# A change to a kernel

A Trainium2 kernel in raw Bass. Each change is traced through the code before it is run; then its result is given, and at the end why.

## The inputs

From the reference program:

~~~python
kernel_name = 'mk_adaln_attn_ffn_d1_seqx_r8_f5a783'
~~~

The reference program's inputs, by name, type and shape:

~~~text
x: float32 [32, 32, 512]
itok_Bx16_0_63: int32 [32, 16]
itok_B_207_1644: int32 [32]
itok_B_14_62: int32 [32]
L0_cond_Wq: float32 [4096, 512]
L0_cond_Wk: float32 [1024, 512]
L0_cond_Wv: float32 [1024, 512]
L0_cond_Wo: float32 [512, 4096]
L0_cond_q_norm_w: float32 [128]
L0_cond_k_norm_w: float32 [128]
L0_cond_k_cache: float32 [64, 32, 8, 128]
L0_cond_v_cache: float32 [64, 32, 8, 128]
L0_attn_Lambda_ri: float32 [64, 2]
L0_attn_p_ri: float32 [64, 2]
L0_attn_q_ri: float32 [64, 2]
L0_attn_Vc_ri: float32 [64, 64, 2]
L0_attn_Ct_ri: float32 [1, 64, 2]
L0_attn_Bp: float32 [64, 1]
L0_attn_D: float32 [1]
L0_attn_log_step: float32 [1]
L0_cond2_W: float32 [512, 512]
L0_cond2_b: float32 [512]
L0_cond2_lora_A: float32 [64, 512, 16]
L0_cond2_lora_B: float32 [64, 512, 16]
L0_ffn_W: float32 [512, 512]
L0_ffn_b: float32 [512]
L0_ffn_Wq: float32 [256, 512]
L0_ffn_Wk: float32 [256, 512]
L0_ffn_A: float32 [8, 16, 512]
L0_ffn_Bm: float32 [8, 512, 16]
~~~

## The kernel

This version passes the check below. Parts that the changes do not touch are left out, as marked.

~~~python
from contextlib import ExitStack
import numpy as np
import concourse.bass as bass
from concourse import mybir
F32 = mybir.dt.float32
F32R = mybir.dt.float32r
I32 = mybir.dt.int32
ALU = mybir.AluOpType
ACT = mybir.ActivationFunctionType
AX = mybir.AxisListType
ds = bass.ds
P = 128
BATCH, SEQ, HID = 32, 32, 512
D, HQ, HK = 128, 32, 8
PAGES, PSIZE, NPP = 64, 32, 16
LC = NPP * PSIZE
LK = LC + SEQ
PRING = 4
HALVES = 2
HB = BATCH // HALVES
HT = HB * SEQ
TILES = HT // P
KC = HID // P
GU = 4
UNITS = HK // GU
NS = GU - 1
NSB = UNITS * NS
SLOTS = 4
NSTATE = 64
RANK, NLORA = 16, 64
EXPERTS, DK = 8, 32
GRP = P // RANK
NGRP = HB // GRP
BLOCKS = 24
PROJ = 12 * TILES
KU = 2 * TILES
NQK = 10 * TILES
LAG = 6
STEPS = HB * HK
QUADS = STEPS // GU
BIG = 2.0 ** 100
MAGIC = 12582912.0
TWO_PI = 2.0 * np.pi
# ... lines 44 to 46 left out
PI_LO = 3.14159250
EPS = 1e-6
SCALE = 1.0 / float(np.sqrt(D))
LORA_SCALING = 2.0
IN_RANGE = "the block table names pages of the cache"
SPLIT = 9
CONST_PARTS = [("ident", P), ("iota", LC), ("invf", D // 2), ("seqpos", 1), ("lmask", GRP * SEQ),
               ("opr", 4), ("opi", 4), ("omr", 4), ("omi", 4)]
CONST_AT = {}
# ... lines 56 to 59 left out
NCONST = _at
def w_count(n):
    return 16 * (BLOCKS // SLOTS - (n % SLOTS == 0))
def w_landed(n):
    return 16 * (n // SLOTS + (n % SLOTS != 0))
# ... lines 65 to 67 left out
    def put(name, a):
        c[:, CONST_AT[name][0]:CONST_AT[name][1]] = a
# ... lines 70 to 84 left out
def build(nc, xT_d, w_d, amat_d, bmT_d, kpages_d, vpages_d, lA_d, lB_d, rows_d, vcT_d, bp_d, dls_d,
          norm_d, bias_d, table_d, lens_d, lens_td, ids_d, const_d, dft_d, out_d):
    kn_d = nc.dram_tensor("k_new", (BATCH, UNITS, D, GU * SEQ), F32, kind="Internal").ap()
    vn_d = nc.dram_tensor("v_new", (BATCH, GU * SEQ, UNITS * D), F32, kind="Internal").ap()
    kp_t = nc.dram_tensor("conv_kernel", (2 * HID,), F32, kind="Internal")
    kp_d = kp_t.ap()
    with ExitStack() as ctx:
        def sb(name, shape, dt=F32):
            return ctx.enter_context(nc.sbuf_tensor(name, shape, dt))
        def sem(name):
            return ctx.enter_context(nc.semaphore(name))
        PS = ctx.enter_context(nc.psum_tensor("PS", [P, 8 * 512], F32))
        def bank(n):
            return PS[:, 512 * n:512 * (n + 1)]
        KSZ, VSZ = (NPP + 1) * HK * PSIZE, 4 * HK * D + UNITS * D
        KVSZ = 18944
        with nc.sbuf_tensor("qo_parts", [P, HB * HQ * SEQ], F32R) as qo_parts, \
                nc.sbuf_tensor("ring_parts", [P, SLOTS * KC * 512], F32R) as ring_parts, \
                nc.sbuf_tensor("kv_parts", [P, KVSZ], F32R) as kv_parts:
# ... lines 104 to 135 left out
        def con(name):
            a, b = CONST_AT[name]
            return consts[:, a:b]
        ident = con("ident")
        oT = qo[:, :].rearrange("p (b n t) -> p b n t", b=HB, n=HQ)
        oT_lo = qo_parts[:, :].rearrange("p (b n t) -> p b n t", b=HB, n=HQ)
        def slot_lo(n):
            return ring_parts[:, n * 2048:(n + 1) * 2048].rearrange("p (c n) -> p c n", c=KC)
        def slot(n):
            return ring[:, n * 2048:(n + 1) * 2048].rearrange("p (c n) -> p c n", c=KC)
        def prob(n):
            at = 2 * 2048 + (n - 1) * LK
            return prob0[:, :] if n == 0 else ring[:, at:at + LK]
        prob_new = ring[:, 2 * 2048 + 3 * LK:2 * 2048 + 3 * LK + UNITS * P].rearrange("p (u x) -> p u x", u=UNITS)
        def kbuf(u):
            return kv[:, u * KSZ:(u + 1) * KSZ].rearrange("p (j g t) -> p j g t", g=HK, t=PSIZE)
        def kbuf_lo(u):
            return kv_parts[:, u * KSZ:(u + 1) * KSZ].rearrange("p (j g t) -> p j g t", g=HK, t=PSIZE)
        def vbuf(u):
            at = 2 * KSZ + u * VSZ
            return kv[:, at:at + 4 * HK * D].rearrange("p (c n) -> p c n", c=4)
        def vnew(u):
            at = 2 * KSZ + u * VSZ + 4 * HK * D
            return kv[:, at:at + UNITS * D]
# ... lines 160 to 171 left out
        def v_stage(col, m):
            return stage[:, m % 2, :] if col else first_stage[:, m, :]
# ... lines 174 to 180 left out
        def part(at, n):
            return qo[:, at:at + n]
        uT = [mask[:, 0, 0:LC], mask[:, 1, 0:LC], probT[:, 0, :], probT[:, 1, :]]
        x1T = part(2048, 2048).rearrange("p (c n) -> p c n", c=KC)
# ... lines 185 to 188 left out
        cond_hi = kv_parts[:, 9216:11264].rearrange("p (c n) -> p c n", c=KC)
        x1_hi = kv_parts[:, 11264:13312].rearrange("p (c n) -> p c n", c=KC)
        x1_lo = [k_hi[:, 0, 0:512], k_hi[:, 1, 0:512],
                 q_hi[:, :, :].rearrange("p u x -> p (u x)")[:, 0:512],
                 q_lo[:, :, :].rearrange("p u x -> p (u x)")[:, 0:512]]
# ... lines 194 to 202 left out
        def scratch(n):
            free[0] += n
            return kv[:, free[0] - n:free[0]]
# ... lines 206 to 221 left out
        S = scratch(32).rearrange("p (r v c) -> p r v c", r=2, v=4)
# ... lines 223 to 226 left out
        NANG = TILES * D // 2
# ... lines 228 to 237 left out
        w_in = [sem(f"w_in{n}") for n in range(SLOTS)]
# ... lines 239 to 259 left out
        chi_ready = sem("chi_ready")
        clo_ready = sem("clo_ready")
        x1hi_ready = sem("x1hi_ready")
        x1lo_ready = sem("x1lo_ready")
# ... lines 264 to 335 left out
        sp_past, pool_past, dve_past = sem("sp_past"), sem("pool_past"), sem("dve_past")
# ... lines 337 to 339 left out
        NMISC = 3 + 2 + 4
        @block.sync
        def _(sp):
# ... lines 343 to 345 left out
            def load_w(h, n, i=0):
                if n < 4:
                    sp.wait_ge(w_free, h * (BLOCKS // 2) + n + 1)
                elif n < 16:
                    sp.wait_ge(proj_ready, h * PROJ + i * (4 * TILES) + (n - 3) * TILES)
                else:
                    sp.wait_ge(w_free, h * (BLOCKS // 2) + n - 11)
                if n == 20:
                    sp.wait_ge(kp_out, 16)
                    src = bass.AP(kp_t, 1, [[1, P], [P, KC], [1, HID]])
                    sp.dma_start(slot(n % SLOTS), src).then_inc(w_in[n % SLOTS], 16)
                    return
                m = n if n < 20 else n - 1
                src = w_d[ds(i * SLOTS + m, 1), :, :].rearrange("a p n -> (a p) n")
                sp.dma_start(ring[:, (n % SLOTS) * 2048:(n % SLOTS + 1) * 2048], src)\
                    .then_inc(w_in[n % SLOTS], 16)
            def load_first(h):
                if h:
                    sp.wait_ge(w_free, h * (BLOCKS // 2) + 1)
                for c in range(KC):
                    rows = slice(c * P, (c + 1) * P)
                    sp.dma_start(xA[:, c, :], xT_d[rows, h * HT:(h + 1) * HT]).then_inc(x_in[c], 16)
                    sp.dma_start(slot(0)[:, c, :], w_d[0, :, c * 512:(c + 1) * 512]).then_inc(w_first_in[c], 16)
                    if not h and c == 1:
                        for r in range(4):
# ... lines 371 to 382 left out
            with sp.Fori(0, HALVES) as h:
# ... lines 384 to 390 left out
                def page_registers(b):
                    _, pages = nc.values_load_multi_w_load_instructions(
                        table[0:1, ds(b * NPP, NPP)], engines=(mybir.EngineType.SP,),
                        min_val=0, max_val=PAGES - 1, skip_runtime_bounds_check_because=IN_RANGE)
                    return pages
                def load_key_pages(par, pages, first, last):
                    for j in range(first, last):
                        sp.dma_start(kbuf(par)[:, j, :, :].rearrange("p g t -> p (g t)"),
                                     kpages_d[ds(pages[j], 1), :, :].rearrange("a p n -> (a p) n"))\
                            .then_inc(k_in[par], 16)
                def load_new_keys(b, par):
                    sp.dma_start(kbuf(par)[:, NPP, :, :].rearrange("p (u g) t -> p u (g t)", u=UNITS),
                                 kn_d[ds(h * HB + b, 1), :, :, :].rearrange("a u p n -> p (a u) n"))\
                        .then_inc(k_in[par], 16)
                def load_new_values(b, par, landed):
                    sp.dma_start(vnew(par),
                                 vn_d[ds(h * HB + b, 1), :, :].rearrange("o (t a) n -> (o a) t n", a=GU))\
                        .then_inc(landed, 16)
                value_order = [4 * c + a for c in range(4) for a in (0, 2, 1, 3)]
                def load_value_page(par, j, page):
                    sp.dma_start(vbuf(par)[32 * (j % 4):32 * (j % 4) + 32, j // 4, :],
                                 vpages_d[ds(page, 1), :, :].rearrange("a p n -> (a p) n"))\
                        .then_inc(v_in[par], 16)
                def load_kv(b, par):
                    pages = page_registers(b)
                    sp.wait_ge(k_free, h * HB + b - 1)
                    load_key_pages(par, pages, 0, NPP)
                    sp.wait_ge(v_free, h * (HB - 1) + b - 1)
                    for j in value_order:
                        load_value_page(par, j, pages[j])
# ... lines 421 to 457 left out
                                      bass.AP(rows_d.tensor, 0, [[0, P], [1, 6 * NSTATE]])),
                                     (svec[:, 7, :], bass.AP(rows_d.tensor, 6 * NSTATE, [[0, P], [1, NSTATE]])),
                                     (svec[:, 9, :], bass.AP(rows_d.tensor, 7 * NSTATE, [[0, P], [1, NSTATE]]))]:
                        sp.dma_start(dst, src).then_inc(space_in, 16)
                load_w(h, 15)
                sp.wait_ge(new_turned, QUADS * (h + 1))
                sp.sem_inc(sp_past, 1)
                load_w(h, 14)
                sp.wait_ge(o_done, QUADS * (h + 1))
                sp.sem_inc(sp_past, 1)
                with sp.If(h < 1):
                    sp.dma_start(dft.rearrange("p r c n -> p (r c n)"), dft_d).then_inc(dft_in, 16)
                sp.dma_start(xD, xT_d[:, ds(h * HT, HT)].rearrange("(c p) t -> p c t", p=P))\
                    .then_inc(last_in, 16)
                sp.dma_start(amat.rearrange("p c n -> p (c n)"), amat_d).then_inc(last_in, 16)
                sp.dma_start(bmT, bmT_d).then_inc(last_in, 16)
                for b in range(HB):
                    which = sp.value_load(ids[0:1, ds(h * HB + b, 1)], min_val=0, max_val=NLORA - 1)
                    sp.dma_start(lA[:, b, :, :].rearrange("p c r -> p (c r)"),
                                 lA_d[ds(which, 1), :, :].rearrange("a p n -> (a p) n"))\
                        .then_inc(lora_in, 16)
                    sp.dma_start(lB[(b % GRP) * RANK:(b % GRP + 1) * RANK, b // GRP, :],
                                 lB_d[ds(which, 1), :, :].rearrange("a r n -> (a r) n"))\
                        .then_inc(lora_in, 16)
                for n in range(16, BLOCKS):
                    if n == 20:
                        with sp.If(h < 1):
                            sp.wait_ge(krow_ready, 3)
                            sp.dma_start(kp_d.rearrange("(a n) -> a n", a=1), krow).then_inc(kp_out, 16)
                    load_w(h, n)
                with sp.If(h < 1):
                    sp.dma_start(table[:, :], table_d[:, HB * NPP:]).then_inc(table_in, 16)
                    load_first(1)
                    for n in range(1, 3):
                        load_w(1, n)
                for o in range(KC):
                    sp.wait_ge(out_ready, KC * (h + 1) + o + 1)
                    sp.dma_start(out_d[o * P:(o + 1) * P, ds(h * HT, HT)], outT[:, o, :]).then_inc(out_done, 16)
                with sp.If(h < 1):
                    load_w(1, 3)
                sp.wait_ge(out_done, 16 * KC * (h + 1))
                sp.sem_inc(half_free, 1)
            sp.wait_ge(out_done, 16 * KC * HALVES)
        @block.gpsimd
        def _(pool):
            def lower_of(h, n, c, i=0):
                pool.wait_ge(bhi_ready, h * PROJ + i * (4 * KC) + n * KC + c + 1)
                pool.sem_inc(pool_past, 1)
                nc.gpsimd.tensor_tensor(slot_lo(n % SLOTS)[:, c, :], slot(n % SLOTS)[:, c, :],
                                        block_hi[:, (n % 2) * KC + c, :], ALU.subtract)\
                    .then_inc(blo_ready, 1)
            for c in range(KC):
                lower_of(0, 0, c)
            with pool.Fori(0, HALVES) as h:
                def lower(n, c, i=0):
                    lower_of(h, n, c, i)
                for c in range(KC):
                    lower(1, c)
                for n in range(KU):
                    lower(2 + n // TILES, n % TILES)
                with pool.Fori(0, 2) as i:
                    for n in range(4 * TILES):
                        lower(4 + n // TILES, n % TILES, i)
                def scale_probs(b, g, early=False):
                    u, a = g // GU, g % GU
                    pool.wait_ge(rinv_ready, h * STEPS + b * HK + g + 1)
                    if a == 0 and not early:
                        pool.wait_ge(new_turned, h * QUADS + b * UNITS + u - 1)
                    pool.sem_inc(pool_past, 1)
                    main, new = prob(g % PRING)[:, 0:LC], prob(g % PRING)[:, LC:LK]
                    nc.gpsimd.tensor_scalar(prob_new[:, u, a * SEQ:(a + 1) * SEQ], new, rinv[:, g:g + 1], 1.0,
                                            ALU.mult, ALU.mult).then_inc(new_scaled, 1)
                    nc.gpsimd.tensor_scalar(main, main, rinv[:, g:g + 1], 1.0, ALU.mult, ALU.mult)\
                        .then_inc(p_ready, 1)
                def lower_key(b, par, g):
                    e = g // GU * NS + g % GU
                    pool.wait_ge(khi_ready, (h * HB + b) * NSB + e + 1)
                    pool.sem_inc(pool_past, 1)
                    nc.gpsimd.tensor_tensor(
                        kbuf_lo(par)[:, :, g, :], kbuf(par)[:, :, g, :],
                        k_hi[:, e % 2, :].rearrange("p (j t) -> p j t", t=PSIZE), ALU.subtract)\
                        .then_inc(klo_ready, 1)
                def lower_keys(b, par, first, last=False):
                    if first:
                        lower_key(b, par, 0)
                    for g in range(HK):
                        if g % GU == NS and g < HK - 1:
                            lower_key(b, par, g + 1)
                        elif g == HK - 1 and not last:
                            lower_key(b + 1, 1 - par, 0)
                        elif 0 < g % GU < NS:
                            lower_key(b, par, g)
                        if g >= 2:
                            scale_probs(b, g - 2, first)
                        elif not first:
                            scale_probs(b - 1, g - 2 + HK)
                lower_keys(0, 0, True)
                with pool.Fori(0, HB // 2 - 1) as bb:
                    lower_keys(bb * 2 + 1, 1, False)
                    lower_keys(bb * 2 + 2, 0, False)
                lower_keys(HB - 1, 1, False, True)
                for g in range(HK - 2, HK):
                    scale_probs(HB - 1, g)
                for head in range(HQ):
                    n, a = head // 4, head % 4
                    pool.wait_ge(whi_ready, h * HQ + head + 1)
                    pool.sem_inc(pool_past, 1)
                    nc.gpsimd.tensor_tensor(slot_lo(n % SLOTS)[:, a, :], slot(n % SLOTS)[:, a, :],
                                            whi[:, a, :], ALU.subtract).then_inc(wlo_ready, 1)
                for c in range(KC):
                    pool.wait_ge(chi_ready, h * KC + c + 1)
                    pool.sem_inc(pool_past, 1)
                    nc.gpsimd.tensor_tensor(slot_lo(1)[:, c, :], slot(1)[:, c, :], cond_hi[:, c, :], ALU.subtract)\
                        .then_inc(clo_ready, 1)
                for n in range(2 * KC):
                    pool.wait_ge(lhi_ready, h * (2 * KC) + n + 1)
                    pool.sem_inc(pool_past, 1)
                    nc.gpsimd.tensor_tensor(slot_lo(2 + n // KC)[:, n % KC, :], slot(2 + n // KC)[:, n % KC, :],
                                            last_hi[:, n // KC, n % KC, :], ALU.subtract)\
                        .then_inc(llo_ready, 1)
                with pool.If(h < 1):
                    for c in range(KC):
                        lower_of(1, 0, c)
        @block.scalar
        def _(act):
            for dst, src in [(consts[:, :], const_d),
                             (lens_bi[:, :], bass.AP(lens_d.tensor, 0, [[0, P], [1, BATCH]])),
                             (normw[:, :, :].rearrange("p a n -> p (a n)"),
                              bass.AP(norm_d.tensor, 0, [[0, P], [1, 2 * D]]))]:
                act.dma_start(dst, src).then_inc(misc_in, 16)
            act.wait_ge(warm_ready, 1)
            nc.scalar.activation(warm[:, 1:2], warm[:, 0:1], ACT.Copy).then_inc(warmed, 1)
            def upper_first(h):
                for c in range(KC):
                    act.wait_ge(x_in[c], 16 * (h + 1))
                    nc.scalar.activation(x_hi[:, c, :], xA[:, c, :], ACT.Copy).then_inc(xhi_ready, 1)
                    act.wait_ge(w_first_in[c], 16 * (h + 1))
                    nc.scalar.activation(block_hi[:, c, :], slot(0)[:, c, :], ACT.Copy).then_inc(bhi_ready, 1)
            upper_first(0)
            with act.Fori(0, HALVES) as h:
                def upper(n, c, i=0):
                    if c == 0:
                        act.wait_ge(w_in[n % SLOTS], h * w_count(n) + i * 16 + w_landed(n))
                        if n >= 2:
                            act.wait_ge(proj_ready, h * PROJ + i * (4 * TILES) + (n - 1) * TILES)
                    nc.scalar.activation(block_hi[:, (n % 2) * KC + c, :], slot(n % SLOTS)[:, c, :], ACT.Copy)\
                        .then_inc(bhi_ready, 1)
                def keep_v(col, m):
                    unit = m if col == 0 else TILES + NQK + m
                    act.wait_ge(proj_ready, h * PROJ + unit + 1)
                    if col == 0:
                        pass
                    elif m < 2:
                        act.wait_ge(kn_out[m % 2], 8 * KU * (h + 1))
                    else:
                        act.wait_ge(vn_out[m % 2], h * (8 * KU) + 48)
                    nc.scalar.activation(v_stage(col, m), bank(m if col == 1 and m < 2 else 4 + m), ACT.Copy)\
                        .then_inc(v_read, 1)
                def send_v(m):
                    act.wait_ge(v_read, h * (2 * TILES) + TILES + m + 1)
                    act.dma_start(vn_d[ds(h * HB + 4 * m, 4), :, D:2 * D]
                                  .rearrange("b (t a) d -> (b t) a d", a=GU),
                                  v_stage(1, m).rearrange("p (a d) -> p a d", a=GU))\
                        .then_inc(vn_out[m % 2], 16)
# ... lines 622 to 637 left out
                def root(n, dst, src):
                    act.wait_ge(var_ready, 3 * h + n + 1)
                    nc.scalar.activation(dst, src, ACT.Sqrt).then_inc(root_ready, 1)
                def store_k(n):
# ... lines 642 to 644 left out
                    nc.scalar.activation(
                        stage[:, n % 2, :].rearrange("p (b a t) -> p b a t", b=4, a=4),
                        bank(4 + n % 2).rearrange("p (a b t) -> p b a t", a=4, b=4),
                        ACT.Copy).then_inc(turn_read, 1)
                    act.wait_ge(turn_read, h * NQK + n + 1)
                    act.dma_start(kn_d[ds(h * HB + (n % TILES) * 4, 4), n // TILES, :, :]
# ... lines 651 to 653 left out
                def keep_q(n, i=0):
                    q = n - KU
                    act.wait_ge(turned, h * NQK + i * (4 * TILES) + n + 1)
                    m, blk = q % TILES, q // TILES
                    dst = qo[:, m * 4096:(m + 1) * 4096].rearrange("p (b g x) -> p b g x", b=4, g=HK)
                    dst = dst[:, :, i * 4 + blk, :].rearrange("p b (a t) -> p b a t", a=4)
                    nc.scalar.activation(dst, bank(4 + n % 2).rearrange("p (a b t) -> p b a t", a=4, b=4),
                                         ACT.Copy).then_inc(turn_read, 1)
                for c in range(KC):
                    upper(1, c)
# ... lines 664 to 699 left out
                def upper_q(u, at):
                    nc.scalar.activation(q_hi[:, u, :], qo[:, ds(at, NS * D)], ACT.Copy).then_inc(qhi_ready, 1)
                    nc.scalar.activation(q_now[:, u, :], qo[:, ds(at + NS * D, D)], ACT.Copy).then_inc(q_copied, 1)
                def upper_keys(b, par, g):
                    if g == 0:
                        act.wait_ge(k_in[par], h * (136 * HB) + (b - par) * 136 + 272)
                    e = g // GU * NS + g % GU
                    nc.scalar.activation(k_hi[:, e % 2, :].rearrange("p (j t) -> p j t", t=PSIZE),
                                         kbuf(par)[:, :, g, :], ACT.Copy).then_inc(khi_ready, 1)
                def mask_of(b, par):
                    nc.scalar.activation(rq[:, par, :], rowscale[:, ds(b * HK, HK)], ACT.Copy).then_inc(mask_ready, 1)
                    nc.scalar.activation(mask[:, par, 0:LC], con("iota"), ACT.Relu,
                                         bias=lens_b[:, ds(h * HB + b, 1)]).then_inc(mask_ready, 1)
                def spread_new(b, u):
                    act.wait_ge(new_turned, h * QUADS + b * UNITS + u + 1)
                    if isinstance(b, int) and b == 0 and u == 0:
                        act.wait_ge(spread_clear, h + 1)
                    else:
                        act.wait_ge(o_done, h * QUADS + b * UNITS + u)
                    act.sem_inc(act_past, 1)
                    for a in range(GU):
                        rows = slice(a * SEQ, (a + 1) * SEQ)
                        nc.scalar.activation(spread[rows, a * P:(a + 1) * P], PS[rows, 2560:2688], ACT.Copy)\
                            .then_inc(spread_ready, 1)
                def keep_o(b, u):
                    act.wait_ge(o_done, h * QUADS + b * UNITS + u + 1)
                    act.sem_inc(act_past, 1)
                    nc.scalar.activation(qo[:, ds(b * (HQ * SEQ) + u * GU * D, GU * D)], bank(6 + u), ACT.Copy)\
                        .then_inc(ot_read, 1)
                def load_new_keys(b, par):
                    act.wait_ge(k_free, h * HB + b - 1)
                    act.sem_inc(act_past, 1)
                    act.dma_start(kbuf(par)[:, NPP, :, :].rearrange("p (u g) t -> p u (g t)", u=UNITS),
                                  kn_d[ds(h * HB + b, 1), :, :, :].rearrange("a u p n -> p (a u) n"))\
                        .then_inc(k_in[par], 16)
                def load_new_values(b, par):
                    act.wait_ge(v_free, h * (HB - 1) + b - 1)
                    act.sem_inc(act_past, 1)
                    act.dma_start(vnew(par),
                                  vn_d[ds(h * HB + b, 1), :, :].rearrange("o (t a) n -> (o a) t n", a=GU))\
                        .then_inc(v_in[par], 16)
                def step(b, par, g, first, last=False):
# ... lines 742 to 758 left out
                    if g % GU == 0 and g < HK:
                        nb, u = (b, 1) if g == 0 else ((b + 1) % HB, 0)
                        upper_q(u, nb * (HQ * SEQ) + u * GU * D)
                    if g % GU == 2 and not (first and g < GU):
                        spread_new(b if g > GU else b - 1, int(g < GU))
# ... lines 764 to 801 left out
                def upper_w(head):
                    n, a = head // 4, head % 4
                    if a == 0:
                        act.wait_ge(w_in[n % SLOTS], h * w_count(n) + w_landed(12 + n))
                    if head >= 4:
                        act.wait_ge(parts_used, h * HQ + head - 2)
                    nc.scalar.activation(whi[:, a, :], slot(n % SLOTS)[:, a, :], ACT.Copy)\
                        .then_inc(whi_ready, 1)
                def upper_o(head):
                    if head == 0:
                        act.wait_ge(ot_read, QUADS * (h + 1) - 1)
                    if head == HQ // 2:
                        act.wait_ge(ot_read, QUADS * (h + 1))
                    nc.scalar.activation(ohi[:, head % 4, :].rearrange("p (b t) -> p b t", b=HB),
                                         oT[:, :, head, :], ACT.Copy).then_inc(ohi_ready, 1)
                upper_w(0)
                upper_w(1)
                keep_o(HB - 1, 0)
                upper_o(0)
                spread_new(HB - 1, 1)
                upper_o(1)
                keep_o(HB - 1, 1)
                for head in range(HQ):
                    if head >= 2:
                        upper_w(head)
                        upper_o(head)
                    if head == 7:
                        with act.If(h < 1):
                            act.wait_ge(bvec_ready, 1)
                            for v in range(2):
                                nc.scalar.activation(svec[:, 6 + 2 * v, :], bank(7)[:, v * NSTATE:(v + 1) * NSTATE],
                                                     ACT.Copy).then_inc(bvec_copied, 1)
                for c in (3, 2):
                    act.wait_ge(u_ready, 4 * h + KC - c)
                    nc.scalar.activation(uT[c], bank(c), ACT.Copy).then_inc(u_act, 1)
                act.wait_ge(u_ready, 4 * h + 4)
                act.wait_ge(w_in[1], h * 96 + 96)
                for c in range(KC):
                    nc.scalar.activation(cond_hi[:, c, :], slot(1)[:, c, :], ACT.Copy).then_inc(chi_ready, 1)
                def upper_last(b, c):
                    act.wait_ge(w_in[2 + b], h * 96 + 96)
                    nc.scalar.activation(last_hi[:, b, c, :], slot(2 + b)[:, c, :], ACT.Copy).then_inc(lhi_ready, 1)
                for t in range(KC):
                    act.wait_ge(x1_ready, 4 * h + t + 1)
                    nc.scalar.activation(x1_hi[:, t, :], x1T[:, t, :], ACT.Copy).then_inc(x1hi_ready, 1)
                for n in range(2 * KC):
                    upper_last(n // KC, n % KC)
                for c in range(KC):
                    act.wait_ge(z_ready, 4 * h + c + 1)
                    nc.scalar.activation(zT[:, c, :], bank(1 + c), ACT.Identity, bias=bias[:, c:c + 1])\
                        .then_inc(z_read, 1)
                    act.wait_ge(z_read, 4 * h + c + 1)
                    nc.scalar.activation(z_hi[:, c, :], zT[:, c, :], ACT.Copy).then_inc(zhi_ready, 1)
                with act.If(h < 1):
                    upper_first(1)
                for m in range(TILES):
                    act.wait_ge(qk_ready, 4 * h + m + 1)
                    nc.scalar.activation(qf[:, m, :], PS[:, 2560 + (m % 2) * 512:2816 + (m % 2) * 512],
                                         ACT.Copy).then_inc(q_read, 1)
                act.wait_ge(shifted, h + 1)
                nc.scalar.activation(small[:, 2, :], small[:, 1, :], ACT.Exp, scale=1.0 / float(np.sqrt(DK)))\
                    .then_inc(exped, 1)
                act.wait_ge(wht_ready, h + 1)
                nc.scalar.activation(whT, bank(4), ACT.Copy).then_inc(wht_read, 1)
        @block.tensor
        def _(pe):
            def transform():
                pe.wait_ge(roots_ready, 1)
                pe.wait_ge(dft_in, 16)
                for c in range(4):
                    for r in range(2):
                        mm = nc.tensor.matmul(PS[0:1, 3584:4096], S[:, r, 0, c:c + 1], dft[:, r, c, :],
                                              start=(c == 0 and r == 0), stop=(c == 3 and r == 1))
                mm.then_inc(kern_ready, 1)
            with pe.Fori(0, HALVES) as h:
                def turn(n, i=0):
                    at = h * NQK + i * (4 * TILES) + n
                    pe.wait_ge(rot_ready, at + 1)
                    if n >= 2:
                        pe.wait_ge(turn_read, at - 1)
                    for a in range(4):
                        mm = nc.tensor.transpose(bank(4 + n % 2)[:, a * P:(a + 1) * P],
                                                 rot[:, n % 8, a * D:(a + 1) * D], ident)
                    mm.then_inc(turned, 1)
                def tile(n, m, dst, i=0):
                    hi = block_hi[:, (n % 2) * KC:(n % 2 + 1) * KC, :]
                    lo = slot_lo(n % SLOTS)
                    at = h * PROJ + i * (4 * TILES) + n * TILES
                    ms = slice(m * P, (m + 1) * P)
# ... lines 891 to 915 left out
                for c in range(KC):
# ... lines 917 to 926 left out
                    for m in range(TILES):
                        mm = nc.tensor.matmul(bank(4 + m), x_hi[:, c, m * P:(m + 1) * P], slot_lo(0)[:, c, :],
                                              start=False, stop=(c == KC - 1))
                        if c == KC - 1:
# ... lines 931 to 995 left out
                def turn_new(b, u, first):
                    pe.wait_ge(new_scaled, h * STEPS + b * HK + (u + 1) * GU)
                    if not (first and u == 0):
                        pe.wait_ge(spread_ready, GU * (h * QUADS + b * UNITS + u))
                    nc.tensor.transpose(PS[:, 2560:2688], prob_new[:, u, :], ident).then_inc(new_turned, 1)
# ... lines 1001 to 1020 left out
                def values_new(b, par, u):
                    if isinstance(b, int) and b == 0 and u == 0:
                        pe.wait_ge(spread_clear, h + 1)
                        pe.wait_ge(first_vnew_in, 16 * (h + 1))
                    pe.wait_ge(spread_ready, GU * (h * QUADS + b * UNITS + u + 1))
                    nc.tensor.matmul(bank(6 + u), vnew(par)[:, u * D:(u + 1) * D], spread, start=False, stop=True)\
                        .then_inc(o_done, 1)
# ... lines 1028 to 1061 left out
                for head in range(HQ):
                    n, a = head // 4, head % 4
                    w, o = slot_lo(n % SLOTS)[:, a, :], oT_lo[:, :, head, :]
                    pe.wait_ge(whi_ready, h * HQ + head + 1)
                    pe.wait_ge(ohi_ready, h * HQ + head + 1)
                    order = range(KC) if head < HQ - 1 else range(KC - 1, -1, -1)
                    for k, c in enumerate(order):
# ... lines 1069 to 1071 left out
                        if k == 0:
                            mm.then_inc(parts_used, 1)
                            pe.wait_ge(wlo_ready, h * HQ + head + 1)
                        nc.tensor.matmul(bank(c), w[:, cs], ohi[:, a, :], start=False, stop=False)
                        if k == 0:
                            pe.wait_ge(olo_ready, h * HQ + head + 1)
                        mm = nc.tensor.matmul(bank(c), whi[:, a, cs], o, start=False,
                                              stop=(head == HQ - 1))
# ... lines 1080 to 1088 left out
                    if head == 23:
                        with pe.If(h < 1):
                            transform()
                pe.wait_ge(w_in[0], (h + 1) * w_count(0))
                for t in range(KC):
                    for c in range(KC - 1, KC - 2 - t, -1):
# ... lines 1095 to 1108 left out
                def cond(o):
                    os = slice(o * P, (o + 1) * P)
                    for c in range(KC):
                        pe.wait_ge(x1hi_ready, 4 * h + c + 1)
                        nc.tensor.matmul(bank(1 + o), cond_hi[:, c, os], x1_hi[:, c, :], start=(c == 0), stop=False)
                        nc.tensor.matmul(bank(1 + o), slot_lo(1)[:, c, os], x1_hi[:, c, :], start=False, stop=False)
                        pe.wait_ge(x1lo_ready, 4 * h + c + 1)
                        nc.tensor.matmul(bank(1 + o), cond_hi[:, c, os], x1_lo[c], start=False, stop=False)
                def cond_lora(o):
                    for r in range(NGRP):
                        mm = nc.tensor.matmul(PS[:, 512 * (1 + o) + 256 * r:512 * (1 + o) + 256 * (r + 1)],
                                              lB[:, r, o * P:(o + 1) * P], inter[:, 256 * r:256 * (r + 1)],
                                              start=False, stop=(r == NGRP - 1))
                    mm.then_inc(z_ready, 1)
                pe.wait_ge(clo_ready, KC * (h + 1))
                pe.wait_ge(u_dve, 2 * h + 2)
                cond(0)
# ... lines 1126 to 1143 left out
                def last(o, c):
                    os = slice(o * P, (o + 1) * P)
                    nc.tensor.matmul(bank(o), last_hi[:, 1, c, os], z_hi[:, c, :], start=(c == 0), stop=False)
                    nc.tensor.matmul(bank(o), last_hi[:, 1, c, os], z_lo[:, c, :], start=False, stop=False)
                    return nc.tensor.matmul(bank(o), slot_lo(3)[:, c, os], z_hi[:, c, :], start=False, stop=False)
# ... lines 1149 to 1175 left out
                def combine(o):
                    nc.tensor.matmul(bank(o), bmT[:, o * P:(o + 1) * P], whT, start=False, stop=True)\
                        .then_inc(o_ready, 1)
# ... lines 1179 to 1198 left out
        def _(dve):
            V = nc.vector
            count = [0]
            def link(ins):
                count[0] += 1
                ins.then_inc(own, 1)
                dve.wait_ge(own, count[0])
            def positions():
                dve.wait_ge(misc_in, 16 * NMISC)
                link(V.tensor_copy(pos[:, :], lens_i[:, :]))
                link(V.tensor_copy(lens_b[:, :], lens_bi[:, :]))
                link(V.tensor_scalar(lens_b[:, :], lens_b[:, :], -BIG, BIG, ALU.mult, ALU.add))
                link(V.memset(mask[:, :, LC:LK], 0.0))
                link(V.tensor_scalar(pos[:, :], pos[:, :], con("seqpos"), None, ALU.add))
            def angles(h):
# ... lines 1214 to 1221 left out
                dve.wait_ge(ang_step, base + 2)
                V.tensor_scalar(angn, angn, MAGIC, None, ALU.subtract).then_inc(ang_step, 1)
                for k, part_ in enumerate((C1, C2, C3)):
                    dve.wait_ge(ang_step, base + 3 + k)
# ... lines 1226 to 1238 left out
            def steps():
                link(V.tensor_scalar(bpB, ident[0:NSTATE, :], 0.0, bp, ALU.mult, ALU.add))
                dve.sem_inc(bpb_ready, 1)
                dve.wait_ge(gain_ready, 1)
                link(V.tensor_scalar(gain[:, 1:2], gain[:, 0:1], 2.0, None, ALU.mult))
                link(V.tensor_scalar(gm[:, 0, :], con("omr"), gain[:, 1:2], None, ALU.mult))
                link(V.tensor_scalar(gm[:, 1, :], con("omi"), gain[:, 1:2], None, ALU.mult))
            def row(v):
                return svec[:, v, :].unsqueeze(1).to_broadcast([P, 4, NSTATE])
            def col(a):
                return a.unsqueeze(2).to_broadcast([P, 4, NSTATE])
            def denominators_re():
                link(V.tensor_tensor(dpart[:, 0], row(0), col(con("opr")), ALU.mult))
                link(V.tensor_tensor(dt2, row(1), col(con("opi")), ALU.mult))
                link(V.tensor_tensor(dpart[:, 0], dpart[:, 0], dt2, ALU.subtract))
                link(V.tensor_tensor(dd[:, 0], col(gm[:, 0, :]), dpart[:, 0], ALU.subtract))
            def denominators_im():
                link(V.tensor_tensor(dpart[:, 1], row(0), col(con("opi")), ALU.mult))
                link(V.tensor_tensor(dt2, row(1), col(con("opr")), ALU.mult))
                link(V.tensor_tensor(dpart[:, 1], dpart[:, 1], dt2, ALU.add))
                link(V.tensor_tensor(dd[:, 1], col(gm[:, 1, :]), dpart[:, 1], ALU.subtract))
            def moduli():
                link(V.tensor_tensor(den, dd[:, 0], dd[:, 0], ALU.mult))
                link(V.tensor_tensor(dt2, dd[:, 1], dd[:, 1], ALU.mult))
                link(V.tensor_tensor(den, den, dt2, ALU.add))
            def inverses():
                link(V.reciprocal(den, den))
            def inverse_parts():
                link(V.tensor_tensor(inv[:, 0], dd[:, 0], den, ALU.mult))
                link(V.scalar_tensor_tensor(inv[:, 1], dd[:, 1], -1.0, den, ALU.mult, ALU.mult))
            def xs(v):
                return svec[:, v:v + 2, :].unsqueeze(2).to_broadcast([P, 2, 2, NSTATE])
            def ys(v):
                return svec[:, v:v + 2, :].unsqueeze(1).to_broadcast([P, 2, 2, NSTATE])
            t4 = tmp4.rearrange("p (a b n) -> p a b n", a=2, b=2)
            def numerators_re():
                dve.wait_ge(bvec_copied, 2)
                link(V.tensor_tensor(v4[:, 0], xs(2), ys(6), ALU.mult))
                link(V.tensor_tensor(t4, xs(4), ys(8), ALU.mult))
                link(V.tensor_tensor(v4[:, 0], v4[:, 0], t4, ALU.add))
            def numerators_im():
                link(V.tensor_tensor(v4[:, 1], xs(2), ys(8), ALU.mult))
                link(V.tensor_tensor(t4, xs(4), ys(6), ALU.mult))
                link(V.tensor_tensor(v4[:, 1], v4[:, 1], t4, ALU.subtract))
            def vb(r):
                return vv[:, r].unsqueeze(2).to_broadcast([P, 4, 4, NSTATE])
            def ib(r):
                return inv[:, r].unsqueeze(1).to_broadcast([P, 4, 4, NSTATE])
            def products(a):
                link(V.tensor_tensor(big1, vb(0), ib(a), ALU.mult))
            def cross_products(b):
                link(V.tensor_tensor(big2, vb(1), ib(b), ALU.mult))
            def combined(op):
                link(V.tensor_tensor(big1, big1, big2, op))
            def summed(r):
                link(V.tensor_reduce(S[:, r], big1, AX.X, ALU.add))
            def cmul(o, a, b):
                link(V.tensor_tensor(cx[:, o], a[0], b[0], ALU.mult))
                link(V.tensor_tensor(cx[:, 22], a[1], b[1], ALU.mult))
                link(V.tensor_tensor(cx[:, o], cx[:, o], cx[:, 22], ALU.subtract))
                link(V.tensor_tensor(cx[:, o + 1], a[0], b[1], ALU.mult))
                link(V.tensor_tensor(cx[:, 22], a[1], b[0], ALU.mult))
                link(V.tensor_tensor(cx[:, o + 1], cx[:, o + 1], cx[:, 22], ALU.add))
            def c2(o):
                return (cx[:, o], cx[:, o + 1])
            def sv(v):
                return (S[:, 0, v], S[:, 1, v])
            one_plus = (con("opr"), con("opi"))
            def inverse_sum():
                cmul(0, one_plus, sv(3))
                link(V.tensor_scalar(cx[:, 0], cx[:, 0], 1.0, None, ALU.add))
            def inverse():
                link(V.tensor_tensor(cx[:, 2], cx[:, 0], cx[:, 0], ALU.mult))
                link(V.tensor_tensor(cx[:, 3], cx[:, 1], cx[:, 1], ALU.mult))
                link(V.tensor_tensor(cx[:, 2], cx[:, 2], cx[:, 3], ALU.add))
                link(V.reciprocal(cx[:, 3], cx[:, 2]))
                link(V.tensor_tensor(cx[:, 4], cx[:, 0], cx[:, 3], ALU.mult))
                link(V.scalar_tensor_tensor(cx[:, 5], cx[:, 1], -1.0, cx[:, 3], ALU.mult, ALU.mult))
            def at_roots():
                cmul(10, c2(8), c2(6))
                link(V.tensor_tensor(S[:, 0, 0], S[:, 0, 0], cx[:, 10], ALU.subtract))
                link(V.tensor_tensor(S[:, 1, 0], S[:, 1, 0], cx[:, 11], ALU.subtract))
            def lower_x(h, parts=range(KC)):
                for c in parts:
                    dve.wait_ge(xhi_ready, h * KC + c + 1)
                    V.tensor_tensor(x_lo[:, c, :], xA[:, c, :], x_hi[:, c, :], ALU.subtract)\
                        .then_inc(xlo_ready, 1)
# ... lines 1326 to 1329 left out
            with dve.Fori(0, HALVES) as h:
                angles(h)
                dve.wait_ge(trig_ready, 2 * h + 2)
                def wn(kind, lo):
                    return normw[:, kind, lo:lo + H2].unsqueeze(1).to_broadcast([P, TILES, H2])
# ... lines 1335 to 1378 left out
                def norm_keys(blk):
                    dve.wait_ge(sq_done, NQK * h + TILES * (blk + 1))
                    V.tensor_scalar(rstd[:, 0, :], ss[:, blk, :], 1.0 / D, EPS, ALU.mult, ALU.add)\
                        .then_inc(var_ready, 1)
                    inverse_roots(blk, *(rstd[:, v, :] for v in range(4)))
                    dve.wait_ge(k_added, KU * h + TILES * (blk + 1))
                    for m in range(TILES):
                        r3 = rot[:, (4 * blk + m) % 8, :].rearrange("p (a x) -> p a x", a=4)
                        V.tensor_tensor(r3, r3, rstd[:, 3, 4 * m:4 * m + 4].unsqueeze(2)
                                        .to_broadcast([P, 4, D]), ALU.mult).then_inc(rot_ready, 1)
                def lower_q(u, at):
                    V.tensor_tensor(q_lo[:, u, :], qo[:, at], q_hi[:, u, :], ALU.subtract).then_inc(qlo_ready, 1)
                def norm_rows():
                    dve.wait_ge(sq_done, NQK * (h + 1))
# ... lines 1393 to 1413 left out
                def step(b, par, g, first):
# ... lines 1415 to 1436 left out
                    if g < HK and g % GU == 1:
                        nb, u = (b, 1) if g == 1 else ((b + 1) % HB, 0)
                        dve.wait_ge(qhi_ready, h * (QUADS + 1) + b * UNITS + g // GU + 2)
                        dve.sem_inc(dve_past, 1)
                        lower_q(u, ds(nb * (HQ * SEQ) + u * GU * D, NS * D))
                for g in range(HK):
                    step(0, 0, g, True)
# ... lines 1444 to 1456 left out
                def lower(head):
                    o, hi = oT[:, :, head, :], ohi[:, head % 4, :].rearrange("p (b t) -> p b t", b=HB)
                    dve.wait_ge(ohi_ready, h * HQ + head + 1)
                    V.tensor_tensor(oT_lo[:, :, head, :], o, hi, ALU.subtract).then_inc(olo_ready, 1)
                with dve.If(h < 1):
                    for head in range(HQ):
                        lower(head)
                        if head == 1:
# ... lines 1465 to 1484 left out
                        elif head == 12:
                            combined(ALU.subtract)
                        elif head == 13:
                            summed(0)
# ... lines 1489 to 1504 left out
                        elif head == 22:
                            at_roots()
                            dve.sem_inc(roots_ready, 1)
                        elif head == 29:
                            dve.wait_ge(kern_ready, 1)
                            V.memset(krow[:, 0:HID], 0.0).then_inc(krow_ready, 1)
                            V.tensor_copy(krow[:, HID:2 * HID], PS[0:1, 3584:4096]).then_inc(krow_ready, 1)
                            dve.wait_ge(krow_ready, 2)
                            V.tensor_scalar(krow[:, HID:HID + 1], krow[:, HID:HID + 1], dls[0:1, 0:1], None, ALU.add)\
                                .then_inc(krow_ready, 1)
                with dve.If(h > 0):
                    for head in range(HQ):
                        lower(head)
                for c in (1, 0):
                    dve.wait_ge(u_ready, 4 * h + KC - c)
                    V.tensor_copy(uT[c], bank(c)).then_inc(u_dve, 1)
                dve.wait_ge(lora_in, 16 * 2 * HB * (h + 1))
                dve.wait_ge(last_in, 48 * (h + 1))
                for g in range(NGRP):
                    V.tensor_copy(lA_packed[:, g, :, :].rearrange("p c (b r) -> p b c r", b=GRP),
                                  lA[:, g * GRP:(g + 1) * GRP, :, :]).then_inc(lora_packed, 1)
                for t in range(KC):
                    dve.wait_ge(y_ready, 4 * h + t + 1)
                    V.tensor_tensor(x1T[:, t, :], bank(4 + t), xD[:, t, :], ALU.add).then_inc(x1_ready, 1)
                    dve.wait_ge(x1hi_ready, 4 * h + t + 1)
                    V.tensor_tensor(x1_lo[t], x1T[:, t, :], x1_hi[:, t, :], ALU.subtract).then_inc(x1lo_ready, 1)
                dve.wait_ge(inter_ready, h + 1)
                V.tensor_tensor(inter.rearrange("p (r n) -> p r n", r=NGRP),
                                bank(0).rearrange("p (r n) -> p r n", r=NGRP),
                                con("lmask").unsqueeze(1).to_broadcast([P, NGRP, GRP * SEQ]), ALU.mult)\
                    .then_inc(interm, 1)
                for c in range(KC):
                    dve.wait_ge(zhi_ready, 4 * h + c + 1)
                    V.tensor_tensor(z_lo[:, c, :], zT[:, c, :], z_hi[:, c, :], ALU.subtract).then_inc(zlo_ready, 1)
                with dve.If(h < 1):
                    lower_x(1)
                for m in range(TILES):
                    dve.wait_ge(q_read, 4 * h + m + 1)
                    V.tensor_tensor(prod[:, m, :], PS[:, 2816 + (m % 2) * 512:3072 + (m % 2) * 512],
                                    qf[:, m, :], ALU.mult).then_inc(prod_ready, 1)
                dve.wait_ge(prod_ready, 4 * h + 4)
                base = h * 5
                me = small[:, 0, :].rearrange("p (m e) -> p m e", m=TILES)
                def bc(a):
                    return a.unsqueeze(2).to_broadcast([P, TILES, EXPERTS])
                V.tensor_reduce(small[:, 0, :], prod.rearrange("p m (e k) -> p (m e) k", k=DK), AX.X, ALU.add)\
                    .then_inc(gate, 1)
                dve.wait_ge(gate, base + 1)
                V.tensor_reduce(small[:, 4, 0:TILES], me, AX.X, ALU.max).then_inc(gate, 1)
                dve.wait_ge(gate, base + 2)
                V.tensor_tensor(small[:, 1, :].rearrange("p (m e) -> p m e", m=TILES), me,
                                bc(small[:, 4, 0:TILES]), ALU.subtract).then_inc(shifted, 1)
                dve.wait_ge(exped, h + 1)
                ex = small[:, 2, :].rearrange("p (m e) -> p m e", m=TILES)
# ... lines 1559 to 1570 left out
                for o in range(KC):
                    dve.wait_ge(o_ready, 4 * h + o + 1)
                    V.scalar_tensor_tensor(outT[:, o, :], bank(o), bias[:, KC + o:KC + o + 1], x1T[:, o, :],
                                           ALU.add, ALU.add).then_inc(out_ready, 1)
def kernel(**inputs):
# ... lines 1576 to 1578 left out
    def chunked(w):
        return w.T.reshape(-1, P, w.shape[0]).transpose(1, 0, 2)
    def blocks(w):
        return np.stack([chunked(w[n:n + 512]).reshape(P, -1) for n in range(0, w.shape[0], 512)])
# ... lines 1583 to 1616 left out
    for name, v in arrays.items():
        v = np.ascontiguousarray(v)
        feed[f"in_{name}"] = v
        args.append(nc.dram_tensor(f"in_{name}", v.shape, mybir.dt.from_np(v.dtype),
                                   kind="ExternalInput").ap())
    out = nc.dram_tensor("out", (HID, BATCH * SEQ), F32, kind="ExternalOutput").ap()
# ... lines 1623 to 1626 left out
~~~

## The check

Each version is built for the chip and then run in the instruction-level simulator with its race detector on. The run must end, and the outputs must be finite and agree with the reference within bounds. A version can fail by a data race, a semaphore race, a deadlock, NaN or inf, wrong values, a read of memory that it has not written, or a refusal by the build. The simulator fills memory that was never written with NaN and refuses most reads of bytes that still belong to an earlier tile.

## Change 1, to the kernel above

~~~diff
--- before.py
+++ after.py
@@ -479,7 +479,7 @@
                     sp.dma_start(lB[(b % GRP) * RANK:(b % GRP + 1) * RANK, b // GRP, :],
                                  lB_d[ds(which, 1), :, :].rearrange("a r n -> (a r) n"))\
                         .then_inc(lora_in, 16)
-                for n in range(16, BLOCKS):
+                for n in (16, 17, 18, 19, 21, 20, 22, 23):
                     if n == 20:
                         with sp.If(h < 1):
                             sp.wait_ge(krow_ready, 3)
@@ -564,11 +564,12 @@
                     pool.sem_inc(pool_past, 1)
                     nc.gpsimd.tensor_tensor(slot_lo(n % SLOTS)[:, a, :], slot(n % SLOTS)[:, a, :],
                                             whi[:, a, :], ALU.subtract).then_inc(wlo_ready, 1)
-                for c in range(KC):
-                    pool.wait_ge(chi_ready, h * KC + c + 1)
-                    pool.sem_inc(pool_past, 1)
-                    nc.gpsimd.tensor_tensor(slot_lo(1)[:, c, :], slot(1)[:, c, :], cond_hi[:, c, :], ALU.subtract)\
-                        .then_inc(clo_ready, 1)
+                    if head >= HQ - KC:
+                        c = head - (HQ - KC)
+                        pool.wait_ge(chi_ready, h * KC + c + 1)
+                        pool.sem_inc(pool_past, 1)
+                        nc.gpsimd.tensor_tensor(slot_lo(1)[:, c, :], slot(1)[:, c, :], cond_hi[:, c, :],
+                                                ALU.subtract).then_inc(clo_ready, 1)
                 for n in range(2 * KC):
                     pool.wait_ge(lhi_ready, h * (2 * KC) + n + 1)
                     pool.sem_inc(pool_past, 1)
@@ -825,6 +826,11 @@
                     if head >= 2:
                         upper_w(head)
                         upper_o(head)
+                    if head == HQ - KC:
+                        act.wait_ge(w_in[1], h * 96 + 96)
+                    if head >= HQ - KC:
+                        c = head - (HQ - KC)
+                        nc.scalar.activation(cond_hi[:, c, :], slot(1)[:, c, :], ACT.Copy).then_inc(chi_ready, 1)
                     if head == 7:
                         with act.If(h < 1):
                             act.wait_ge(bvec_ready, 1)
@@ -835,9 +841,6 @@
                     act.wait_ge(u_ready, 4 * h + KC - c)
                     nc.scalar.activation(uT[c], bank(c), ACT.Copy).then_inc(u_act, 1)
                 act.wait_ge(u_ready, 4 * h + 4)
-                act.wait_ge(w_in[1], h * 96 + 96)
-                for c in range(KC):
-                    nc.scalar.activation(cond_hi[:, c, :], slot(1)[:, c, :], ACT.Copy).then_inc(chi_ready, 1)
                 def upper_last(b, c):
                     act.wait_ge(w_in[2 + b], h * 96 + 96)
                     nc.scalar.activation(last_hi[:, b, c, :], slot(2 + b)[:, c, :], ACT.Copy).then_inc(lhi_ready, 1)
@@ -1526,8 +1529,9 @@
                 for t in range(KC):
                     dve.wait_ge(y_ready, 4 * h + t + 1)
                     V.tensor_tensor(x1T[:, t, :], bank(4 + t), xD[:, t, :], ALU.add).then_inc(x1_ready, 1)
-                    dve.wait_ge(x1hi_ready, 4 * h + t + 1)
-                    V.tensor_tensor(x1_lo[t], x1T[:, t, :], x1_hi[:, t, :], ALU.subtract).then_inc(x1lo_ready, 1)
+                    for c in ((), (0,), (1,), (2, 3))[t]:
+                        dve.wait_ge(x1hi_ready, 4 * h + c + 1)
+                        V.tensor_tensor(x1_lo[c], x1T[:, c, :], x1_hi[:, c, :], ALU.subtract).then_inc(x1lo_ready, 1)
                 dve.wait_ge(inter_ready, h + 1)
                 V.tensor_tensor(inter.rearrange("p (r n) -> p r n", r=NGRP),
                                 bank(0).rearrange("p (r n) -> p r n", r=NGRP),
~~~

### Trace

1. The hunks, in order.
   - SP loads blocks in the order 16, 17, 18, 19, 21, 20, 22, 23. This touches ring slots 1 and 0, `w_free`, `w_in[1]`, `w_in[0]`, `krow_ready` and `kp_out`.
   - Pool computes the four `slot_lo(1)` lower parts inside heads 28 to 31 (`chi_ready`, `clo_ready`).
   - ScalarE gains the wait on `w_in[1]` and the four `cond_hi` copies in heads 28 to 31.
   - ScalarE loses the same wait and copies after `u_ready`.
   - VectorE computes `x1_lo[c]` one trip later: nothing at t=0, c=0 at t=1, c=1 at t=2, c=2 and 3 at t=3.

2. What does load 21 wait for? `load_w` gives `w_free >= h*12 + 10` for n=21 and `h*12 + 9` for n=20. The increments are in left-out lines, but the waits fix their meaning. Load 16 needs 5, load 17 needs 6, and the next half's block 0 needs 13. With an offset of 4, blocks 12 to 19 bring 5 to 12 and block 20 brings 13. So 10 means that block 17 (heads 20 to 23, slot 1) is free. Waiting for 10 and then 9 on one queue is harmless. The source index is m=20 for n=21, as before.

3. Does the swap upset a slot's count? Slot 1 takes blocks 1, 5, 9, 13, 17, 21: 6*16 = 96 per half, so `h*96 + 96` is 96 and then 192. Slot 0 takes 4, 8, 12, 16, 20 on `w_in[0]`, giving 80, which is `w_count(0)`. The swapped blocks are on different semaphores. The earlier wait on slot 1, in `upper_w(20)`, is for `w_landed(17)` = 80. Block 21 can start only after PE has freed block 17, which followed that wait. The next increment of `w_in[1]`, from block 1 of half 1, needs `w_free` 14, that is block 21 used. No foreign increment can fill the 96.

4. Does ScalarE's wait at head 28 close a cycle? In half 0, SP's n=20 path waits `krow_ready >= 3`, which VectorE reaches only after `lower(29)`. That needs `ohi_ready` 30, which ScalarE issues at head 29, after its new wait on `w_in[1]`. With the old order, block 21 would sit behind block 20 and the ring would close. In the new order load 21 is issued before the `krow_ready` wait. It needs only PE through block 17. Head 23 needs `whi_ready` 24, `ohi_ready` 24, `wlo_ready` 24 and `olo_ready` 24, all issued before ScalarE's head 28. PE's `transform()` after head 23 needs `roots_ready`, which VectorE gives after head 22. The chain ends. Blocks 18 and 19, used by heads 24 to 31, still precede 21 on SP.

5. Does Pool stall PE? At head 28 Pool does `wlo_ready` 29, then waits `chi_ready >= h*4 + 1`. ScalarE does `whi` 29 and `ohi` 29, then the first `cond_hi` copy. At head 29 `upper_w` waits `parts_used >= 27`, the first matmul of head 26, whose lower half Pool finished before head 28. At head 31 the number is 29, the first matmul of head 28, which comes before PE's wait on `wlo_ready` 29 and needs only the two upper parts of that head. Pool's last copy waits `chi_ready` 4, issued by ScalarE right after head 31's two copies. All advance.

6. Are the slot 1 bytes safe? Heads 28 to 31 are block 19, n=7, slot 3. Slot 1's old users are heads 20 to 23. PE freed it before the load, and PE's reads followed Pool's and ScalarE's through `wlo_ready` and `whi_ready`. Pool overwrites `slot_lo(1)[:, c]` only after `chi_ready` says that ScalarE has read that c. PE's `cond` waits `clo_ready >= KC*(h+1)`, so it sees all four. The `clo_ready` and `pool_past` counts per half remain 4 and unchanged.

7. Are the `cond_hi` bytes, `kv_parts[:, 9216:11264]`, free by head 28? KSZ = 17*8*32 = 4352, so the key buffers end at 8704. `vbuf(0)` runs from 8704 to 12800 and holds sequence 14. `keep_o(HB - 1, 1)` waits `o_done >= QUADS*(h+1)` on ScalarE before the head loop, so all value matmuls are done. Other buffers may share the range, since `scratch` takes from `kv` and its start is left out. `dft` has 2*4*512 = 4096 elements and could be there. Its last reader is `transform()`, before head 24. ScalarE's `parts_used >= h*32 + 26` at head 28 is head 25's first matmul, and the Trainium skill's TensorE page says that matmuls complete in program order, so that reader is done.

8. Could VectorE's own scratch be there? VectorE's uses of `S`, `cx` and the rest end with `at_roots()` at head 22. PE reached head 25 past `olo_ready` 25, so VectorE is past `lower(24)`. The exception is `krow`, written at head 29 and then read by the DMA to `kp_d`. Formerly the chain `kp_out`, block 21 behind it on SP, `w_in[1]` ordered it before `cond_hi`; now nothing does. Its address is in the left-out lines, so no overlap is shown.

9. What ordering went with the removed ScalarE block? `cond(0)` writes bank 1 after `u_dve >= 2h+2`, and banks 2 and 3 later. ScalarE's reads of banks 3 and 2 precede its `x1_hi` copies, and `cond` waits `x1hi_ready`. The bank reads stay closed without the old chain through `chi_ready`.

10. Does the `x1_lo` delay break a count? Order of increments is c=0, 1, 2, 3, each after `x1hi_ready >= 4h+c+1`. PE waits `x1lo_ready >= 4h+c+1` in the same order. At t=1 VectorE waits for `y_ready` 2, then for `x1_hi` 0, which ScalarE issues after `x1_ready` 1. At t=3 it waits for `x1_hi` 2 and 3, after `x1_ready` 4 already issued. All four parts are written once, and operands and index agree. The printed `cond` is the first consumer.

11. Weighing. The riskiest new access is ScalarE's early write of `cond_hi`. It is closed against attention by `o_done` and against the transform by `parts_used`; only the unseen place of `krow` remains. The threatened deadlock is closed by loading block 21 ahead of block 20. The forecast is a pass.

Verdict before the run: it passes the check (chance of passing: 77 in 100).

### Result

The version passed the check. It also gave the right result on a Trainium2 chip.

## Why change 1 passed

A near version deadlocked:

~~~text
DeadlockException: Deadlock detected!
simulate(): machine quiescent with 10 timeline(s) still parked — deadlock:
  Core 0: ACT waits for SP, SP waits for DVE, DVE waits for ACT.
  The program has branches, so an instruction said to be still to come may never run.
  Core 0: ACT is stuck at I-3643 (Activation, kernel.py:833): w_in1 (Sem113) is 80 and must be >= 96. SP I-157 (DMACopy, kernel.py:360) adds 16 on each pass of its loop, and SP is stuck in that loop at I-1345; 4 more instructions would add to it.
[cut]
~~~

From that version to this one:

~~~diff
--- before.py
+++ after.py
@@ -480,5 +480,5 @@
                                  lB_d[ds(which, 1), :, :].rearrange("a r n -> (a r) n"))\
                         .then_inc(lora_in, 16)
-                for n in range(16, BLOCKS):
+                for n in (16, 17, 18, 19, 21, 20, 22, 23):
                     if n == 20:
                         with sp.If(h < 1):
~~~

The change moves ScalarE's `act.wait_ge(w_in[1], h * 96 + 96)` to head 28. From then on ScalarE depends on block 21 while VectorE still needs ScalarE's later heads.

Under `range(16, BLOCKS)`, block 20 precedes block 21. In the first half its path runs `sp.wait_ge(krow_ready, 3)`. VectorE adds those three only after `lower(29)`, and that waits for `ohi_ready` 30. ScalarE issues the 30th only at head 29, behind its own wait. The ring is closed.

The near version's message shows it: `ACT waits for SP, SP waits for DVE, DVE waits for ACT`, with `w_in1 (Sem113) is 80 and must be >= 96`. The 80 is blocks 1, 5, 9, 13 and 17. The missing 16 are block 21's. The message does not name SP's wait; from the code it is likely the one on `krow_ready`.

`for n in (16, 17, 18, 19, 21, 20, 22, 23)` issues load 21 before that wait. Its own waits, `w_free` 5 to 8 and then 10, are met by blocks that PE has finished by head 23. `transform()` after head 23 needs `roots_ready`, given after head 22, and `dft_in`, whose load SP issues before block 16.

The deciding rule comes from the code: each queue waits in order, so a load stays behind every wait placed before it.

The trace in hindsight. The forecast was right. Step 4 decided it: it traced `krow_ready`, `lower(29)`, `ohi_ready` 30 and ScalarE's head 28, and named the loading order that opens the ring. The near version's message confirms that ring.

Step 6 is loose on `pool_past`: 4 is only the share of these copies, since Pool's other steps raise that semaphore too. Recounted: 6*16 = 96 on slot 1, 80 on slot 0, `w_free` 10 for block 21, `parts_used` 26, 27 and 29 at heads 28, 29 and 31.

Step 2 inferred the placing of the `w_free` increments, which are left out. Steps 7 and 8 left the addresses of `dft` and `krow` open. For `krow`, the run with the race detector reported no race against the early `cond_hi` copies. That settles the doubt for the simulator only; the chip's right result is one separate run.

To carry over. When a wait for a loaded block is moved earlier on one engine, list every wait that the loading queue passes before that load, and check that none of them needs work the moved wait now holds back.
